# A change to a kernel

A Trainium2 kernel in raw Bass. Each change is traced through the code before it is run; then its result is given, and at the end why.

## The inputs

From the reference program:

~~~python
kernel_name = 'mk_conv_seq_d2_conv_nchw384_r4_2826e3'
~~~

The reference program's inputs, by name, type and shape:

~~~text
x: float32 [16, 96, 56, 56]
L0_conv_dw_w: float32 [96, 1, 7, 7]
L0_conv_dw_b: float32 [96]
L0_conv_ln_w: float32 [96]
L0_conv_ln_b: float32 [96]
L0_conv_w1: float32 [96, 384]
L0_conv_b1: float32 [384]
L0_conv_grn_gamma: float32 [384]
L0_conv_grn_beta: float32 [384]
L0_conv_w2: float32 [384, 96]
L0_conv_b2: float32 [96]
L1_conv_weight: float32 [96, 1, 3, 3]
L1_conv_bias: float32 [96]
~~~

## The kernel

This version passes the check below. Parts that the changes do not touch are left out, as marked.

~~~python
from contextlib import ExitStack
import numpy as np
import concourse.bass as bass
from concourse import mybir
ALU = mybir.AluOpType
ACT = mybir.ActivationFunctionType
AX = mybir.AxisListType
F32 = mybir.dt.float32
F32R = mybir.dt.float32r
BF16 = mybir.dt.bfloat16
I32 = mybir.dt.int32
U32 = mybir.dt.uint32
NIMG, C, H, W = 16, 96, 56, 56
HID = 4 * C
HW = H * W
PAIR = 2 * W
NPAIR = H // 2
JP = NPAIR + 1
CB = 4
RUN = 4 * W
NRUN = H // 4
CR = CB * NRUN
CM = 2 * CR
NI2 = NIMG // 2
IG = 4
G = NIMG // IG
NBATCH = C // CB
NBODY = NBATCH // 2
HALO = 2
SLOTS = NPAIR + 2 * HALO
NPIX = NIMG * NPAIR
NCOL = NIMG * JP
LSTEP = 64
TW = 2 * LSTEP
LPAD = LSTEP
CH = 448
NCH = HW // CH
MT = HID // 128
FIX = 65536.0
AHEAD = ((0, 1), (2,), (3,), ())
LN_EPS = 1e-6
GRN_EPS = 1e-6
SQ_SPLIT = 4
SQ_WIDE = SQ_SPLIT * CH
Z_USES = ((NCH + 1) // 2, NCH // 2)
LEAD = 2
def need(eng, sem, value):
    if isinstance(value, int) and value <= 0:
        return
    eng.wait_ge(sem, value)
def forwards(v, n):
    (part, (bank, _), (step, _)) = v.ap
    return bass.AP(tensor=v.tensor, offset=v.offset + LSTEP - 1,
                   ap=[part, [LSTEP, n], [bank, 2], [-1, W]])
def z_slot(p, t):
    return 2 * p + t % 2
def build(nc, x, dw_w, dw_b, ln_w, ln_b, w1, b1, grn_gamma, grn_beta, w2, b2, cw, cb, out):
    y_dram = nc.dram_tensor("y_scratch", (NIMG, C, H, W), F32)
    z_dram = nc.dram_tensor("z_scratch", (NIMG, C, H, W), F32)
    st_dram = nc.dram_tensor("stats_scratch", (NIMG, HW), F32)
    KA, KC = 4, 2
    lines_a = nc.dram_tensor("lines_a", (LPAD + C * TW * KA + TW + LPAD,), F32)
    lines_c = nc.dram_tensor("lines_c", (LPAD + C * TW * KC + TW + LPAD,), F32)
    with ExitStack() as ctx:
        def sb(name, shape, dt=F32):
            return ctx.enter_context(nc.sbuf_tensor(name, shape, dt))
        def sem(name):
            return ctx.enter_context(nc.semaphore(name))
        ident = sb("ident", [128, 128])
        ones = sb("ones", [128, 128])
# ... lines 71 to 77 left out
        b1t = sb("b1t", [128, MT])
        b1g = sb("b1g", [128, MT])
        w2r = sb("w2r", [128, MT, C])
        w2s = sb("w2s", [128, 2, MT, C])
        gam = sb("gam", [128, MT])
        bet = sb("bet", [128, MT])
        lnw = sb("lnw", [C, 1])
        lnb = sb("lnb", [C, 1])
        b2c = sb("b2c", [C, 1])
        cvec = sb("cvec", [C, 1])
# ... lines 88 to 95 left out
        ARENA, ARENA_R = 28672, 18816
# ... lines 97 to 99 left out
            def __init__(self, region, limit):
                self.region, self.limit, self.at = region, limit, 0
            def __call__(self, parts, *dims):
                size = int(np.prod(dims))
                v = self.region[0:parts, self.at:self.at + size]
                self.at += size
                assert self.at <= self.limit, self.at
                if len(dims) > 1:
                    names = "abcdef"[:len(dims)]
                    v = v.rearrange(f"p ({' '.join(names)}) -> p {' '.join(names)}",
                                    **{n: d for n, d in zip(names[1:], dims[1:])})
                return v
        conv, conv_r = Carve(arena, ARENA), Carve(arena_r, ARENA_R)
        xin = conv(CM, 2, NI2, RUN)
        toep = conv(PAIR, 2, CB, KA * TW)
        toep_h = conv_r(PAIR, 2, CB, KA * TW)
        toep_l = conv_r(PAIR, 2, CB, KA * TW)
        xt_h = conv_r(PAIR, 2, CB, SLOTS, NIMG)
        xt_l = conv_r(PAIR, 2, CB, SLOTS, NIMG)
        yt = conv(TW, 2, NI2, 2, 2, CB * NRUN)
        ost = conv(CM, 2, NI2, RUN)
        mean = conv(TW, NPIX)
        m2 = conv(TW, NPIX)
        dev = conv(TW, NPIX)
        dsq = conv(TW, 2, NPIX)
# ... lines 125 to 134 left out
        la = conv(C, KA * TW)
        lc = conv(C, KC * TW)
        w1r = conv(C, HID)
        w1g = conv(C, HID)
        zrow = conv(1, TW + LPAD)
        bq = [conv(TW, C) for _ in range(3)]
        mlp, mlp_r = Carve(arena, ARENA), Carve(arena_r, ARENA_R)
        yraw = mlp_r(C, 2, HW).bitcast(F32)
        rb = mlp_r(C, 2, HW).bitcast(F32)
        yh = mlp_r(C, HW)
# ... lines 145 to 151 left out
        BANK = 512
        psum = ctx.enter_context(nc.psum_tensor("psum", [128, 8, BANK], F32))
        bank = [psum[:, i, :] for i in range(8)]
        p_in, p_conv = bank[0:2], bank[2:4]
        p_back = [psum[:, 4:6, :], psum[:, 6:8, :]]
        p_stat = psum[:, 0:2, :]
        p_h, p_o = bank[0:3], bank[6:8]
        vt = [b[0:C, 0:CH] for b in bank[3:5]]
# ... lines 160 to 166 left out
        halo = sem("halo")
        lines_made = sem("lines_made")
# ... lines 169 to 172 left out
        stages = {k: {n: sem(f"{k}_{n}") for n in ("x0", "x1", "t0", "t1", "st0", "st1", "th", "tl", "tin", "xh", "xt",
                                                   "conv", "yt", "back", "out")} for k in "ac"}
        wel = sem("wel")
        m2_done = sem("m2_done")
        var_ready = sem("var_ready")
        root_ready = sem("root_ready")
        stat_in = sem("stat_in")
# ... lines 180 to 182 left out
        y_in = [sem("y_in0"), sem("y_in1")]
        x_in = [sem(f"x_in{t}") for t in range(NCH)]
        r_in = [sem("r_in0"), sem("r_in1")]
        r_first = sem("r_first")
        scale_done = sem("scale_done")
        yh_ready = sem("yh_ready")
        yn_ready = sem("yn_ready")
        xc_ready = sem("xc_ready")
# ... lines 191 to 202 left out
        z_ready = sem("z_ready")
        z_out = [sem(f"z_out{i}") for i in range(4)]
        def tile_group(v, p, s, h):
            return v[:, p, :, HALO + h:HALO + NPAIR:2, IG * s:IG * s + IG].rearrange("p c m i -> p i c m")
        def bank_group(s, h):
            return p_in[s % 2][0:PAIR, IG * CR * h:IG * CR * (h + 1)].rearrange("p (i c m) -> p i c m", i=IG, c=CB)
        def rows_group(p, s):
            i = IG // 2 * s
            return ost[:, p, i:i + IG // 2, :].rearrange("p i (n r w) -> p (i n) r w", r=2, w=W)
        def bodies(eng, body, peeled=1):
            for it in range(peeled):
                body(it, it == 0, False)
            with eng.Fori(peeled, NBODY - 1) as it:
                body(it, False, False)
            body(NBODY - 1, False, True)
        def steps(eng, step):
            step(0, 0)
            step(1, 1)
            step(2, 0)
            with eng.Fori(1, (NIMG - 2) // 2) as q:
                step(2 * q + 1, 1)
                step(2 * q + 2, 0)
            step(NIMG - 1, 1)
            step(NIMG, 0)
        x_v = x.rearrange("b c h w -> b c (h w)")
        y_v = y_dram.ap().rearrange("b c h w -> b c (h w)")
        z_v = z_dram.ap().rearrange("b c h w -> b c (h w)")
        out_v = out.rearrange("b c h w -> b c (h w)")
        NSMALL = 11
        block = ctx.enter_context(nc.Block())
        @block.sync
        def _(sp):
            def load_rows(S, src, b, s):
                rows_of = src.rearrange("(i g) c (m t) -> g (c m) i t", g=2, t=RUN)
                for g in range(2):
                    sp.dma_start(xin[CR * g:CR * g + CR, s, :, :], rows_of[g][bass.ds(b * CR, CR)]).then_inc(S[f"x{s}"], 16)
            sp.dma_start(wa, dw_w.rearrange("c o h w -> c (o h w)")).then_inc(dw_in, 16)
            load_rows(stages["a"], x_v, 0, 0)
            for dst, src in ((wc, cw.rearrange("c o h w -> c (o h w)")),
# ... lines 242 to 249 left out
                             (lnb[:, :], ln_b.rearrange("(p o) -> p o", o=1)),
                             (b2c[:, :], b2.rearrange("(p o) -> p o", o=1))):
                sp.dma_start(dst, src, allow_slow_non_contiguous=True).then_inc(small_in, 16)
            def store_lines(lines, made, kt):
                end = LPAD + C * TW * kt
                sp.dma_start(lines.ap()[LPAD:end].rearrange("(c n) -> c n", c=C), made).then_inc(lines_out, 16)
                sp.dma_start(lines.ap()[0:LPAD].rearrange("(o n) -> o n", o=1), zrow[:, 0:LPAD]).then_inc(lines_out, 16)
                sp.dma_start(lines.ap()[end:end + TW + LPAD].rearrange("(o n) -> o n", o=1), zrow).then_inc(lines_out, 16)
            sp.wait_ge(lines_made, 1)
            store_lines(lines_a, la, KA)
            sp.wait_ge(lines_out, 3 * 16)
            def load_tables(S, lines, kt, buf, b, s):
                for r in range(2):
                    shifted = bass.AP(tensor=lines, offset=b * (CB * kt * TW) + LPAD + r * LSTEP - (LSTEP - 1),
                                      ap=[[1, W], [kt * TW, CB], [1, kt * TW]])
                    sp.dma_start(buf[W * r:W * r + W, s, :, 0:kt * TW], shifted).then_inc(S[f"t{s}"], 16)
            def tables_a(b, s):
                need(sp, stages["a"]["tl"], CB * (b - 1))
                load_tables(stages["a"], lines_a, KA, toep, b, s)
            def tables_c(b, s):
                need(sp, stages["c"]["conv"], CB * (b - 1))
                load_tables(stages["c"], lines_c, KC, toep_h.bitcast(F32), b, s)
            def conv_transfers(S, src, dst, tables, ahead):
                runs_of = dst.rearrange("(i g) c (m t) -> g (c m) i t", g=2, t=RUN)
                def store(b, s):
                    sp.wait_ge(S["out"], G * b + G)
                    for g in range(2):
                        sp.dma_start(runs_of[g][bass.ds(b * CR, CR)], ost[CR * g:CR * g + CR, s, :, :]).then_inc(S[f"st{s}"], 16)
                def body(it, first, last):
                    for s in range(2):
                        b = 2 * it + s
                        if not (last and s == 1):
                            need(sp, S["tin"], G * b)
                            load_rows(S, src, b + 1, 1 - s)
                            if ahead:
                                tables(b + 1, 1 - s)
                        if not ahead:
                            tables(b, s)
                        if not (isinstance(b, int) and b < 3):
                            store(b - 3, 1 - s)
                bodies(sp, body, 2)
                for b in range(NBATCH - 3, NBATCH):
                    store(b, b % 2)
            tables_a(0, 0)
            conv_transfers(stages["a"], x_v, y_v, tables_a, True)
            sp.wait_ge(lines_made, 2)
            store_lines(lines_c, lc, KC)
            for s in range(2):
                sp.wait_ge(stages["a"][f"st{s}"], 32 * NBODY)
            sp.wait_ge(lines_out, 6 * 16)
            def load_y(i, p):
                need(sp, scale_done, NCH * (i - 1))
                sp.dma_start(yraw[:, p, :], y_v[i]).then_inc(y_in[p], 16)
            def load_stats(i, p):
                need(sp, scale_done, NCH * (i - 1))
                sp.dma_start(rb[:, p, :], st_dram.ap().rearrange("(i o) t -> i o t", o=1)[i].to_broadcast([C, HW])).then_inc(r_in[p], 16)
            def load_x(i, t):
                need(sp, v_ready, NCH * (i - 1) + t + 1)
                sp.dma_start(xr[:, CH * t:CH * t + CH], x_v[i][:, CH * t:CH * t + CH]).then_inc(x_in[t], 16)
            def store_z(i, p, t):
                sp.wait_ge(z_ready, NCH * i + t + 1)
                sp.dma_start(z_v[i][:, CH * t:CH * t + CH], zt[:, z_slot(p, t), :]).then_inc(z_out[z_slot(p, t)], 16)
            def step(i, p, more_y=True, more_x=True):
                if more_y:
                    load_y(i + 2, p)
                    load_stats(i + 2, p)
                for t in range(NCH):
                    store_z(i - 1, 1 - p, t)
                    if more_x:
                        load_x(i, t)
            load_y(0, 0)
            sp.wait_ge(r_in[0], 16)
            load_y(1, 1)
            for t in range(NCH):
                load_x(0, t)
            load_y(2, 0)
            load_stats(2, 0)
            step(1, 1)
            step(2, 0)
            with sp.Fori(1, (NIMG - 4) // 2) as q:
# ... lines 330 to 337 left out
            load_rows(stages["c"], z_v, 0, 0)
            sp.wait_ge(halo, 2)
            conv_transfers(stages["c"], z_v, out_v, tables_c, False)
            for s in range(2):
                sp.wait_ge(stages["c"][f"st{s}"], 32 * NBODY)
        @block.gpsimd
        def _(pool):
            pool.memset(ident[:, :], 0.0).then_inc(prep, 1)
            pool.iota(rk[:, :].bitcast(I32), pattern=[[1, C]], base=1, channel_multiplier=0).then_inc(prep, 1)
            pool.memset(ones[:, :], 1.0).then_inc(consts, 1)
            pool.memset(halves[:, :], 0.5).then_inc(prep, 1)
            pool.wait_ge(prep, 3)
            pool.affine_select(out=ident[:, :], in_=ident[:, :], compare_op=ALU.not_equal, fill=1.0,
                               base=0, pattern=[[-1, 128]], channel_multiplier=1).then_inc(consts, 1)
            pool.wait_ge(consts, 2)
            A = stages["a"]
            pool.wait_ge(halo, 1)
            def table_low(b, s, p):
                pool.wait_ge(A["th"], CB * b + s + 1)
                need(pool, A["conv"], CB * (b - 2) + s + 1)
                pool.tensor_tensor(toep_l[:, p, s, :], toep[:, p, s, :], toep_h[:, p, s, :].bitcast(F32), ALU.subtract).then_inc(A["tl"], 1)
            for s in range(CB):
                table_low(0, s, 0)
            def add(it, first, last):
                for k in range(2 * CB):
                    p, s = divmod(k, CB)
                    b = 2 * it + p
                    n = CB * b + s
                    if not (last and p == 1):
                        for q in AHEAD[s]:
                            table_low(b + 1, q, 1 - p)
                    pool.wait_ge(wel, 3 * n + 3)
                    need(pool, m2_done, n)
                    pool.tensor_tensor(m2, m2, dsq[:, k % 2, :], ALU.add).then_inc(m2_done, 1)
            bodies(pool, add)
            pool.wait_ge(stages["a"]["conv"], C)
            def low(i, p, t):
                n = NCH * i + t
                pool.wait_ge(yh_ready, n + 1)
                need(pool, h_done, MT * (n + 1 - NCH))
                pool.tensor_tensor(yl[:, CH * t:CH * t + CH], ct[:, (t + p) % 2, :], yh[:, CH * t:CH * t + CH].bitcast(F32),
                                   ALU.subtract).then_inc(yn_ready, 1)
            def step(i, p):
                fixed = isinstance(i, int)
                for t in range(NCH):
                    if t == NCH - 1 and not (fixed and i == NIMG):
                        pool.wait_ge(ss_ready, i + 1)
                        pool.tensor_tensor(gx[:, :], ss3[:, :], halves[:, :], ALU.pow).then_inc(gx_ready, 1)
                    if not (fixed and i >= NIMG - 1):
                        low(i + 1, 1 - p, t)
            for t in range(NCH):
                low(0, 0, t)
            steps(pool, step)
        @block.tensor
        def _(pe):
            pe.wait_ge(consts, 2)
            def bias_products():
                pe.wait_ge(small_in, 16 * NSMALL)
                pe.wait_ge(w1_made, 1)
                for t in range(MT):
                    nc.tensor.matmul(bank[6][:, t:t + 1], w1r[:, 128 * t:128 * t + 128], lnb[:, :], start=True, stop=True)
                nc.tensor.matmul(bank[6][0:C, LSTEP:LSTEP + HID], ones[0:C, 0:C], w1g, start=True, stop=True)
                for t in range(MT):
                    mm = nc.tensor.matmul(bank[7][0:C, 0:1], w2r[:, t, :], bet[:, t:t + 1], start=(t == 0), stop=(t == MT - 1))
                mm.then_inc(b1_mm, 1)
            def conv_stage(S, kt, slot0, parts, between=None):
                def tin(b, s, p):
                    n = G * b + s
                    if s == 0:
                        pe.wait_ge(S[f"x{p}"], 16 * (b - p) + 32)
                    need(pe, S["xt"], n - 1)
                    for h in range(2):
                        for i in range(IG // 2):
                            at = CM * (IG // 2 * h + i)
                            mm = nc.tensor.transpose(p_in[s % 2][0:PAIR, at:at + CM],
                                                     xin[:, p, IG // 2 * s + i, PAIR * h:PAIR * h + PAIR], ident[0:CM, 0:CM])
                    mm.then_inc(S["tin"], 1)
                def convolve(b, s, p, then_back):
                    n = CB * b + s
                    if s == 0:
                        if S is stages["a"]:
                            pe.wait_ge(S["tl"], CB * b + CB)
                        else:
                            pe.wait_ge(S[f"t{p}"], 16 * (b - p) + 32)
                        pe.wait_ge(S["xt"], G * b + G)
                    need(pe, S["yt"], n - 1)
                    todo = [(k, w, v) for k in range(kt) for w, v in parts]
                    for n, (k, w, v) in enumerate(todo):
                        if then_back and n == len(todo) - 1:
                            back_waits(b - 1, s)
                        mm = nc.tensor.matmul(p_conv[s % 2][:, 0:NCOL], w[:, p, s, TW * k:TW * k + TW],
                                              v[:, p, s, slot0 + k:slot0 + k + JP, :].rearrange("p j i -> p (j i)"),
                                              start=(n == 0), stop=(n == len(todo) - 1))
                    mm.then_inc(S["conv"], 1)
                def back_waits(b, s):
                    if s == 0:
                        pe.wait_ge(S["yt"], CB * b + CB)
                    need(pe, S["out"], G * b + s - 1)
                    if between and isinstance(b, int) and (b, s) == (0, 1):
                        pe.wait_ge(b1_made, 2)
                def back(b, s, p):
                    for n in range(IG):
                        i, h = divmod(n, 2)
                        i += IG // 2 * s
                        for r in range(2):
                            q = LSTEP * (1 - r)
                            mm = nc.tensor.transpose(p_back[s % 2][0:CM, 1 - r, LSTEP * n:LSTEP * n + LSTEP],
                                                     yt[q:q + LSTEP, p, i, (h + 1 - r) % 2].rearrange("p g m -> p (g m)"),
                                                     ident[q:q + LSTEP, q:q + LSTEP])
                    mm.then_inc(S["back"], 1)
                for s in range(G):
                    tin(0, s, 0)
                def body(it, first, last):
                    for p in range(2):
                        b = 2 * it + p
                        if between and first and p == 1:
                            between()
                        for s in range(G):
                            if not (last and p == 1):
                                for q in AHEAD[s]:
                                    tin(b + 1, q, 1 - p)
                            convolve(b, s, p, not (first and p == 0))
                            if not (first and p == 0):
                                back(b - 1, s, 1 - p)
# ... lines 462 to 465 left out
            conv_stage(stages["a"], KA, 0, ((toep_h, xt_h), (toep_h, xt_l), (toep_l, xt_h)), bias_products)
            pe.wait_ge(stages["a"]["out"], C)
            pe.wait_ge(stat_in, 1)
            for g in range(G):
# ... lines 470 to 474 left out
            def up(i, p, t):
                pe.wait_ge(yn_ready, NCH * i + t + 1)
                for m in range(MT):
                    need(pe, gelu_done, MT * (NCH * i + t) + m + 1 - MT)
                    w, cols = slice(128 * m, 128 * m + 128), slice(CH * t, CH * t + CH)
                    nc.tensor.matmul(p_h[m][:, 0:CH], w1h[:, w], yh[:, cols], start=True, stop=False)
                    nc.tensor.matmul(p_h[m][:, 0:CH], w1h[:, w], yl[:, cols], start=False, stop=False)
                    nc.tensor.matmul(p_h[m][:, 0:CH], w1l[:, w], yh[:, cols], start=False, stop=True).then_inc(h_done, 1)
            def down(i, p, t):
                if t == 0:
                    pe.wait_ge(w2_ready, i + 1)
                need(pe, v_ready, NCH * i + t - 1)
                k = (t + p) % 2
                for m in range(MT):
                    mm = nc.tensor.matmul(p_o[k][0:C, 0:CH], w2s[:, p, m, :], hid[:, p, m, CH * t:CH * t + CH],
                                          start=(m == 0), stop=(m == MT - 1))
                mm.then_inc(o_done, 1)
            def step(i, p):
                fixed = isinstance(i, int)
                head, tail = fixed and i == 0, fixed and i == NIMG
                for t in range(NCH + LEAD):
                    if t < NCH and not tail:
                        up(i, p, t)
                    if t == 0 and not head:
                        pe.wait_ge(gx_ready, i)
                        need(pe, v_ready, NCH * (i - 1) - 1)
                        nc.tensor.matmul(p_grn[1 - p], ones[:, :], gx[:, :], start=True, stop=True).then_inc(gsum_done, 1)
                    if t >= LEAD and not head:
                        down(i - 1, 1 - p, t - LEAD)
# ... lines 504 to 507 left out
        def _(act):
            act.wait_ge(small_in, 16 * NSMALL)
            act.wait_ge(halo, 1)
            def conv_stage(S, bias, scale, rows_too):
                def xt_copy(b, s, p):
                    act.wait_ge(S["tin"], G * b + s + 1)
                    if s == 0:
                        need(act, S["conv"], CB * (b - 1))
                    for h in range(2):
                        ins = nc.scalar.activation(tile_group(xt_h, p, s, h), bank_group(s, h), ACT.Identity)
                    ins.then_inc(S["xh"], 1)
                def yt_copy(b, s, p):
                    n = CB * b + s
                    act.wait_ge(S["conv"], n + 1)
                    if s == 0:
                        need(act, S["back"], G * (b - 1))
                    if S is stages["a"]:
                        need(act, wel, 3 * (n - 2 * CB) + 1)
                    cols = p_conv[s % 2][:, 0:NCOL].rearrange("p (j i g) -> p i g j", i=NI2, g=2)
                    to = yt[:, p].rearrange("p i q g (c m) -> p q i g c m", c=CB)[:, :, :, :, s, :]
                    for part, q, shift in ((slice(0, TW), 1, 0), (slice(0, LSTEP), 0, 0), (slice(LSTEP, TW), 0, 1)):
                        j = q + 2 * shift
                        ins = nc.scalar.activation(to[part, q], cols[part, :, :, j:j + 2 * NRUN - 1:2], ACT.Identity,
                                                   bias=bias[part, bass.ds(n, 1)], scale=scale)
                    ins.then_inc(S["yt"], 1)
                def out_copy(b, s, p):
                    act.wait_ge(S["back"], G * b + s + 1)
                    if s == 0:
                        need(act, S[f"st{p}"], 16 * (b - p))
                    nc.scalar.activation(rows_group(p, s), forwards(p_back[s % 2][0:CM], IG), ACT.Identity).then_inc(S["out"], 1)
                def table_high(b, s, p):
                    if s == 0:
                        act.wait_ge(S[f"t{p}"], 16 * (b - p) + 32)
                    need(act, S["conv"], CB * (b - 2) + s + 1)
                    nc.scalar.activation(toep_h[:, p, s, :], toep[:, p, s, :], ACT.Identity).then_inc(S["th"], 1)
                for s in range(G):
                    xt_copy(0, s, 0)
                if rows_too:
                    for s in range(CB):
                        table_high(0, s, 0)
                def body(it, first, last):
                    for p in range(2):
                        b = 2 * it + p
                        for s in range(G):
                            if not (last and p == 1):
                                for q in AHEAD[s]:
                                    xt_copy(b + 1, q, 1 - p)
                                    if rows_too:
                                        table_high(b + 1, q, 1 - p)
                            yt_copy(b, s, p)
                            if rows_too and not (first and p == 0):
                                out_copy(b - 1, s, 1 - p)
                bodies(act, body)
                if rows_too:
                    for s in range(G):
                        out_copy(NBATCH - 1, s, 1)
            conv_stage(stages["a"], bias_a, 1.0, True)
            def squares(i, p, m, part):
                t0, t1 = ((0, SQ_SPLIT), (SQ_SPLIT, NCH))[part]
                act.wait_ge(gelu_done, MT * (NCH * i + t1 - 1) + m + 1)
                need(act, sq_act, 2 * MT * i + MT * part + m)
                nc.scalar.activation(sqd[:, 0:CH * (t1 - t0)], hid[:, p, m, CH * t0:CH * t1], ACT.Square,
                                     accum_out=ss[:, p, m, part:part + 1]).then_inc(sq_act, 1)
            def with_constant(i, t):
                cols = slice(CH * t, CH * t + CH)
                act.wait_ge(x_in[t], 16 * i + 16)
                nc.scalar.activation(xr[:, cols], xr[:, cols], ACT.Identity, bias=cvec[:, 0:1], scale=FIX).then_inc(xc_ready, 1)
# ... lines 575 to 584 left out
            def step(i, p):
                fixed = isinstance(i, int)
                tail = fixed and i == NIMG
                need(act, o_done, NCH * (i - 1))
                for t in range(NCH):
                    if not (fixed and i == 0):
                        with_constant(i - 1, t)
                    if tail:
                        continue
                    for m in range(MT):
                        n = MT * (NCH * i + t) + m
                        act.wait_ge(h_done, n + 1)
                        nc.scalar.activation(hid[:, p, m, CH * t:CH * t + CH], p_h[m][:, 0:CH], ACT.Gelu, bias=b1g[:, m:m + 1]).then_inc(gelu_done, 1)
                    if SQ_SPLIT <= t:
                        squares(i, p, t - SQ_SPLIT, 0)
                if not tail:
                    for m in range(MT):
                        squares(i, p, m, 1)
# ... lines 603 to 606 left out
        def _(dve):
            chain = [0]
            def link(ins):
                chain[0] += 1
                ins.then_inc(dve_chain, 1)
                dve.wait_ge(dve_chain, chain[0])
            def clear_halos():
                for v in (xt_h, xt_l):
                    for slots in (slice(0, HALO), slice(HALO + NPAIR, SLOTS)):
                        ins = dve.memset(v[:, :, :, slots, :].bitcast(F32), 0.0)
                return ins
# ... lines 618 to 635 left out
            def setup():
# ... lines 637 to 651 left out
                        at = (dy + 1) * LSTEP + dx - 1
                        ins = dve.tensor_copy(lc[:, at:at + 1], wc3[:, 3 * dy + dx:3 * dy + dx + 1])
                link(ins)
                dve.sem_inc(lines_made, 1)
                link(dve.tensor_scalar(bq[1], bq[0], FIX, FIX * 32767.0, ALU.mult, ALU.min))
                link(dve.tensor_scalar(bq[1], bq[1], -FIX * 32768.0, None, ALU.max))
                link(dve.tensor_copy(bq[2].bitcast(I32), bq[1]))
# ... lines 659 to 661 left out
                link(dve.tensor_tensor(bias_c[:, :], bq[1], bq[0], ALU.add))
                dve.tensor_scalar(w1g, w1r, lnw[:, 0:1], None, ALU.mult).then_inc(w1_made, 1)
            def finish_setup():
                dve.wait_ge(b1_mm, 1)
                dve.tensor_tensor(b1g[:, :], bank[6][:, 0:MT], b1t[:, :], ALU.add)
                link(dve.scalar_tensor_tensor(out=w1g, in0=bank[6][0:C, LSTEP:LSTEP + HID], scalar=-1.0 / C, in1=w1g, op0=ALU.mult, op1=ALU.add))
                link(dve.tensor_copy(w1h[:, :], w1g))
                dve.tensor_tensor(w1l[:, :], w1g, w1h[:, :].bitcast(F32), ALU.subtract).then_inc(b1_made, 1)
                link(dve.tensor_tensor(cvec[:, :], bank[7][0:C, 0:1], b2c[:, :], ALU.add))
                dve.tensor_scalar(cvec[:, :], cvec[:, :], FIX, None, ALU.mult).then_inc(b1_made, 1)
            A = stages["a"]
            def runs(v):
                return v.rearrange("p (a m) -> p a m", m=NRUN)
            def low_part(S, b, s, p):
                n = G * b + s
                dve.wait_ge(S["xh"], n + 1)
                for h in range(2):
                    ins = dve.tensor_tensor(tile_group(xt_l, p, s, h), bank_group(s, h), tile_group(xt_h, p, s, h).bitcast(F32), ALU.subtract)
                ins.then_inc(S["xt"], 1)
            def conv_stage(S, update, first_thing=None, between=None):
                for s in range(G):
                    low_part(S, 0, s, 0)
                if first_thing:
                    first_thing()
                def body(it, first, last):
                    for p in range(2):
                        b = 2 * it + p
                        if between and first and p == 1:
                            between()
                        for s in range(G):
                            if not (last and p == 1):
                                for q in AHEAD[s]:
                                    low_part(S, b + 1, q, 1 - p)
                            update(b, s, p)
                bodies(dve, body)
            def update(b, s, p):
                n = CB * b + s
                dve.wait_ge(A["yt"], n + 1)
                need(dve, wel, 3 * n)
                dve.tensor_tensor(runs(dev), yt[:, p].rearrange("p i q g (c m) -> p (i q g) c m", c=CB)[:, :, s], runs(mean), ALU.subtract).then_inc(wel, 1)
                dve.wait_ge(wel, 3 * n + 1)
                dve.scalar_tensor_tensor(out=mean, in0=dev, scalar=rk[:, bass.ds(n, 1)], in1=mean, op0=ALU.mult, op1=ALU.add).then_inc(wel, 1)
                need(dve, m2_done, n - 1)
                dve.scalar_tensor_tensor(out=dsq[:, s % 2, :], in0=dev, scalar=ck[:, bass.ds(n, 1)], in1=dev, op0=ALU.mult, op1=ALU.mult).then_inc(wel, 1)
            conv_stage(A, update, setup, finish_setup)
            dve.wait_ge(wel, 3 * C)
            dve.wait_ge(m2_done, C)
            dve.tensor_scalar(var, m2, 1.0 / C, LN_EPS, ALU.mult, ALU.add).then_inc(var_ready, 1)
            def in_order(to, v):
                to = to.rearrange("p (i g m h) -> p h i g m", i=NI2, g=2, h=2)
                v = v.rearrange("p (i q g m) -> p q i g m", i=NI2, q=2, g=2)
                for second in range(2):
                    part = slice(LSTEP * second, LSTEP * second + LSTEP)
                    for h in range(2):
                        ins = dve.tensor_copy(to[part, h], v[part, (h + second) % 2])
                return ins
# ... lines 718 to 724 left out
            dve.wait_ge(stat_t, 1)
            dve.tensor_copy(res1.rearrange("p (g h w) -> p g h w", g=G, h=2), forwards(p_stat[0:IG * NPAIR], G)).then_inc(stat_rows, 1)
            def scale(i, p, t):
                if t == 0:
                    dve.wait_ge(y_in[p], 8 * (i - p) + 16)
                if isinstance(i, int) and i == 0:
                    if t == 0:
                        dve.wait_ge(r_first, 16)
                    else:
                        dve.wait_ge(r_in[0], 16)
                elif t == 0:
                    dve.wait_ge(r_in[p], 8 * (i - p) + 16)
                need(dve, yn_ready, NCH * i + t - 1)
                k = (t + p) % 2
                dve.tensor_tensor(ct[:, k, :], yraw[:, p, CH * t:CH * t + CH], rb[:, p, CH * t:CH * t + CH], ALU.mult).then_inc(scale_done, 1)
            def high(i, p, t):
                dve.wait_ge(scale_done, NCH * i + t + 1)
                need(dve, h_done, MT * (NCH * (i - 1) + t + 1))
                dve.tensor_copy(yh[:, CH * t:CH * t + CH], ct[:, (t + p) % 2, :]).then_inc(yh_ready, 1)
            def normalise(i, p, t):
                for stage in (scale, high):
                    stage(i, p, t)
            def grn_sums(i, p):
                dve.wait_ge(sq_act, 2 * MT * (i + 1))
                dve.tensor_reduce(ss3[:, :], ss[:, p, :, :], AX.X, ALU.add).then_inc(ss_ready, 1)
            def grn_scale(i, p):
                n = 5 * i
                dve.wait_ge(gsum_done, i + 1)
                dve.tensor_reduce(gsum[:, :], p_grn[p], AX.X, ALU.add).then_inc(grn_step, 1)
                dve.wait_ge(grn_step, n + 1)
                dve.tensor_scalar(gden[:, :], gsum[:, :], 1.0 / HID, GRN_EPS, ALU.mult, ALU.add).then_inc(grn_step, 1)
                dve.wait_ge(grn_step, n + 2)
                dve.reciprocal(grec[:, :], gden[:, :]).then_inc(grn_step, 1)
# ... lines 758 to 765 left out
            def residual(i, p, t):
                n = NCH * i + t
                dve.wait_ge(o_done, n + 1)
                dve.wait_ge(xc_ready, n + 1)
                dve.tensor_tensor(vt[(t + p) % 2], xr[:, CH * t:CH * t + CH], p_o[(t + p) % 2][0:C, 0:CH], ALU.add).then_inc(v_ready, 1)
            def nearest(i, p, t):
                k = (t + p) % 2
                dve.wait_ge(v_ready, NCH * i + t + 1)
                dve.tensor_scalar(rt[:, k, :], vt[k], -FIX * 32768.0, FIX * 32767.0, ALU.max, ALU.min).then_inc(r_ready, 1)
            def above(i, p, t):
                k = (t + p) % 2
                dve.wait_ge(r_ready, NCH * i + t + 1)
                dve.tensor_tensor(dt, vt[k], rt[:, k, :], ALU.subtract).then_inc(d_ready, 1)
            def floor_of(i, p, t):
                k = (t + p) % 2
                dve.wait_ge(d_ready, NCH * i + t + 1)
                need(dve, z_out[z_slot(p, t)], 8 * Z_USES[t % 2] * (i - p) + 16 * (t // 2))
                dve.scalar_tensor_tensor(out=zt[:, z_slot(p, t), :], in0=dt, scalar=0.0, in1=rt[:, k, :],
                                         op0=ALU.is_lt, op1=ALU.subtract).then_inc(z_ready, 1)
            def step(i, p):
                fixed = isinstance(i, int)
                head, tail = fixed and i == 0, fixed and i == NIMG
                ahead = not (fixed and i >= NIMG - 1)
                if head:
                    for t in range(1, NCH):
                        normalise(0, 0, t)
                    for t in range(NCH):
                        if t == NCH - 1:
                            grn_sums(i, p)
                        normalise(1, 1, t)
                    return
                grn_scale(i - 1, 1 - p)
                if not (fixed and i == 1):
                    for stage in (residual, nearest, above, floor_of):
                        stage(i - 2, p, NCH - 1)
                for t in range(NCH):
                    if t == NCH - 1 and not tail:
                        grn_sums(i, p)
                    for norm, rnd in ((scale, residual), (high, nearest), (None, above), (None, floor_of)):
                        if norm and ahead:
                            norm(i + 1, 1 - p, t)
                        if t > 0:
                            rnd(i - 1, 1 - p, t - 1)
                if tail:
                    for stage in (residual, nearest, above, floor_of):
                        stage(i - 1, 1 - p, NCH - 1)
# ... lines 812 to 817 left out
            S = stages["c"]
            def out_copy(b, s, p):
                dve.wait_ge(S["back"], G * b + s + 1)
                if s == 0:
                    need(dve, S[f"st{p}"], 16 * (b - p))
                dve.tensor_copy(rows_group(p, s), forwards(p_back[s % 2][0:CM], IG)).then_inc(S["out"], 1)
            def last_batch(b, s, p):
                if not (isinstance(b, int) and b == 0):
                    out_copy(b - 1, s, 1 - p)
# ... lines 827 to 829 left out
_INS = ["x", "L0_conv_dw_w", "L0_conv_dw_b", "L0_conv_ln_w", "L0_conv_ln_b", "L0_conv_w1", "L0_conv_b1",
        "L0_conv_grn_gamma", "L0_conv_grn_beta", "L0_conv_w2", "L0_conv_b2", "L1_conv_weight", "L1_conv_bias"]
def kernel(**inputs):
# ... lines 833 to 838 left out
    for name in _INS:
        a = _np.ascontiguousarray(inputs[name])
        arrays[f"in_{name}_dram"] = a
        args.append(nc.dram_tensor(f"in_{name}_dram", a.shape, _mybir.dt.from_np(a.dtype), kind="ExternalInput").ap())
    args.append(nc.dram_tensor("out_0_dram", (NIMG, C, H, W), F32, kind="ExternalOutput").ap())
# ... lines 844 to 847 left out
~~~

## The check

Each version is built for the chip and then run in the instruction-level simulator with its race detector on. The run must end, and the outputs must be finite and agree with the reference within bounds. A version can fail by a data race, a semaphore race, a deadlock, NaN or inf, wrong values, a read of memory that it has not written, or a refusal by the build. The simulator fills memory that was never written with NaN and refuses most reads of bytes that still belong to an earlier tile. The race detector takes semaphore waits and drains, with what follows from them, as order. Queue order serves between TensorE's matmuls and transposes, except in the row-tile case below; on another engine it does not order a compute instruction's write after an earlier compute instruction's read, whatever the distance. It also counts as data races, when nothing orders them, two engines on one PSUM bank and 32-partition quadrant, reads included; two matmuls from different row tiles of one tiling mode into one bank and quadrant; and two Pool instructions in which different Q7 cores both read or both write the same 16 partitions, the cores being counted from each operand's start partition. A wait on an engine's compute instruction covers its earlier compute instructions. Most reads of SBUF or PSUM bytes last written under another tensor's name are refused, padding included.

## Change 1, to the kernel above

~~~diff
--- before.py
+++ after.py
@@ -60,7 +60,7 @@
     st_dram = nc.dram_tensor("stats_scratch", (NIMG, HW), F32)
     KA, KC = 4, 2
     lines_a = nc.dram_tensor("lines_a", (LPAD + C * TW * KA + TW + LPAD,), F32)
-    lines_c = nc.dram_tensor("lines_c", (LPAD + C * TW * KC + TW + LPAD,), F32)
+    lines_c = nc.dram_tensor("lines_c", (LPAD + C * TW * KC + TW + LPAD,), BF16)
     with ExitStack() as ctx:
         def sb(name, shape, dt=F32):
             return ctx.enter_context(nc.sbuf_tensor(name, shape, dt))
@@ -118,7 +118,6 @@
         xt_l = conv_r(PAIR, 2, CB, SLOTS, NIMG)
         yt = conv(TW, 2, NI2, 2, 2, CB * NRUN)
         ost = conv(CM, 2, NI2, RUN)
-        mean = conv(TW, NPIX)
         m2 = conv(TW, NPIX)
         dev = conv(TW, NPIX)
         dsq = conv(TW, 2, NPIX)
@@ -136,8 +135,10 @@
         lc = conv(C, KC * TW)
         w1r = conv(C, HID)
         w1g = conv(C, HID)
+        lcb = conv(C, KC * TW // 2).bitcast(BF16)
         zrow = conv(1, TW + LPAD)
         bq = [conv(TW, C) for _ in range(3)]
+        toep_b = toep[:, 0, 0:2].rearrange("p c n -> p (c n)").bitcast(BF16).rearrange("p (s c n) -> p s c n", s=2, c=CB)
         mlp, mlp_r = Carve(arena, ARENA), Carve(arena_r, ARENA_R)
         yraw = mlp_r(C, 2, HW).bitcast(F32)
         rb = mlp_r(C, 2, HW).bitcast(F32)
@@ -153,7 +154,8 @@
         psum = ctx.enter_context(nc.psum_tensor("psum", [128, 8, BANK], F32))
         bank = [psum[:, i, :] for i in range(8)]
         p_in, p_conv = bank[0:2], bank[2:4]
-        p_back = [psum[:, 4:6, :], psum[:, 6:8, :]]
+        p_back = {"a": [psum[:, 4:6, :]], "c": [psum[:, 4:6, :], psum[:, 6:8, :]]}
+        mean = bank[6][:, 0:NPIX]
         p_stat = psum[:, 0:2, :]
         p_h, p_o = bank[0:3], bank[6:8]
         vt = [b[0:C, 0:CH] for b in bank[3:5]]
@@ -173,6 +175,7 @@
         stages = {k: {n: sem(f"{k}_{n}") for n in ("x0", "x1", "t0", "t1", "st0", "st1", "th", "tl", "tin", "xh", "xt",
                                                    "conv", "yt", "back", "out")} for k in "ac"}
         wel = sem("wel")
+        tables_turn = sem("tables_turn")
         m2_done = sem("m2_done")
         var_ready = sem("var_ready")
         root_ready = sem("root_ready")
@@ -203,9 +206,9 @@
         z_ready = sem("z_ready")
         z_out = [sem(f"z_out{i}") for i in range(4)]
         def tile_group(v, p, s, h):
-            return v[:, p, :, HALO + h:HALO + NPAIR:2, IG * s:IG * s + IG].rearrange("p c m i -> p i c m")
+            return v[:, p, :, HALO + h:HALO + NPAIR:2, IG * s:IG * s + IG]
         def bank_group(s, h):
-            return p_in[s % 2][0:PAIR, IG * CR * h:IG * CR * (h + 1)].rearrange("p (i c m) -> p i c m", i=IG, c=CB)
+            return p_in[s % 2][0:PAIR, IG * CR * h:IG * CR * (h + 1)].rearrange("p (i c m) -> p c m i", i=IG, c=CB)
         def rows_group(p, s):
             i = IG // 2 * s
             return ost[:, p, i:i + IG // 2, :].rearrange("p i (n r w) -> p (i n) r w", r=2, w=W)
@@ -250,13 +253,13 @@
                              (lnb[:, :], ln_b.rearrange("(p o) -> p o", o=1)),
                              (b2c[:, :], b2.rearrange("(p o) -> p o", o=1))):
                 sp.dma_start(dst, src, allow_slow_non_contiguous=True).then_inc(small_in, 16)
-            def store_lines(lines, made, kt):
+            def store_lines(lines, made, zrow, kt):
                 end = LPAD + C * TW * kt
                 sp.dma_start(lines.ap()[LPAD:end].rearrange("(c n) -> c n", c=C), made).then_inc(lines_out, 16)
                 sp.dma_start(lines.ap()[0:LPAD].rearrange("(o n) -> o n", o=1), zrow[:, 0:LPAD]).then_inc(lines_out, 16)
                 sp.dma_start(lines.ap()[end:end + TW + LPAD].rearrange("(o n) -> o n", o=1), zrow).then_inc(lines_out, 16)
             sp.wait_ge(lines_made, 1)
-            store_lines(lines_a, la, KA)
+            store_lines(lines_a, la, zrow, KA)
             sp.wait_ge(lines_out, 3 * 16)
             def load_tables(S, lines, kt, buf, b, s):
                 for r in range(2):
@@ -267,8 +270,8 @@
                 need(sp, stages["a"]["tl"], CB * (b - 1))
                 load_tables(stages["a"], lines_a, KA, toep, b, s)
             def tables_c(b, s):
-                need(sp, stages["c"]["conv"], CB * (b - 1))
-                load_tables(stages["c"], lines_c, KC, toep_h.bitcast(F32), b, s)
+                need(sp, stages["c"]["th"], b - 1)
+                load_tables(stages["c"], lines_c, KC, toep_b, b, s)
             def conv_transfers(S, src, dst, tables, ahead):
                 runs_of = dst.rearrange("(i g) c (m t) -> g (c m) i t", g=2, t=RUN)
                 def store(b, s):
@@ -293,16 +296,17 @@
             tables_a(0, 0)
             conv_transfers(stages["a"], x_v, y_v, tables_a, True)
             sp.wait_ge(lines_made, 2)
-            store_lines(lines_c, lc, KC)
+            store_lines(lines_c, lcb, zrow.bitcast(BF16)[:, 0:TW + LPAD], KC)
             for s in range(2):
                 sp.wait_ge(stages["a"][f"st{s}"], 32 * NBODY)
             sp.wait_ge(lines_out, 6 * 16)
             def load_y(i, p):
-                need(sp, scale_done, NCH * (i - 1))
                 sp.dma_start(yraw[:, p, :], y_v[i]).then_inc(y_in[p], 16)
-            def load_stats(i, p):
-                need(sp, scale_done, NCH * (i - 1))
-                sp.dma_start(rb[:, p, :], st_dram.ap().rearrange("(i o) t -> i o t", o=1)[i].to_broadcast([C, HW])).then_inc(r_in[p], 16)
+            def load_next(i, p, t):
+                need(sp, scale_done, NCH * (i - 2) + t + 1)
+                cols = slice(CH * t, CH * t + CH)
+                sp.dma_start(yraw[:, p, cols], y_v[i][:, cols]).then_inc(y_in[p], 16)
+                sp.dma_start(rb[:, p, cols], st_dram.ap().rearrange("(i o) t -> i o t", o=1)[i][:, cols].to_broadcast([C, CH])).then_inc(r_in[p], 16)
             def load_x(i, t):
                 need(sp, v_ready, NCH * (i - 1) + t + 1)
                 sp.dma_start(xr[:, CH * t:CH * t + CH], x_v[i][:, CH * t:CH * t + CH]).then_inc(x_in[t], 16)
@@ -310,10 +314,9 @@
                 sp.wait_ge(z_ready, NCH * i + t + 1)
                 sp.dma_start(z_v[i][:, CH * t:CH * t + CH], zt[:, z_slot(p, t), :]).then_inc(z_out[z_slot(p, t)], 16)
             def step(i, p, more_y=True, more_x=True):
-                if more_y:
-                    load_y(i + 2, p)
-                    load_stats(i + 2, p)
                 for t in range(NCH):
+                    if more_y:
+                        load_next(i + 2, p, t)
                     store_z(i - 1, 1 - p, t)
                     if more_x:
                         load_x(i, t)
@@ -322,8 +325,8 @@
             load_y(1, 1)
             for t in range(NCH):
                 load_x(0, t)
-            load_y(2, 0)
-            load_stats(2, 0)
+            for t in range(NCH):
+                load_next(2, 0, t)
             step(1, 1)
             step(2, 0)
             with sp.Fori(1, (NIMG - 4) // 2) as q:
@@ -388,6 +391,16 @@
             for t in range(NCH):
                 low(0, 0, t)
             steps(pool, step)
+            S = stages["c"]
+            def tables(it, first, last):
+                for p in range(2):
+                    b = 2 * it + p
+                    pool.wait_ge(S[f"t{p}"], 16 * (b - p) + 32)
+                    need(pool, S["conv"], CB * (b - 1))
+                    pool.sem_inc(tables_turn, 1)
+                    pool.wait_ge(halo, 2)
+                    pool.tensor_copy(toep_h[:, p, :, 0:KC * TW], toep_b[:, p]).then_inc(S["th"], 1)
+            bodies(pool, tables)
         @block.tensor
         def _(pe):
             pe.wait_ge(consts, 2)
@@ -395,10 +408,10 @@
                 pe.wait_ge(small_in, 16 * NSMALL)
                 pe.wait_ge(w1_made, 1)
                 for t in range(MT):
-                    nc.tensor.matmul(bank[6][:, t:t + 1], w1r[:, 128 * t:128 * t + 128], lnb[:, :], start=True, stop=True)
-                nc.tensor.matmul(bank[6][0:C, LSTEP:LSTEP + HID], ones[0:C, 0:C], w1g, start=True, stop=True)
+                    nc.tensor.matmul(bank[7][:, t:t + 1], w1r[:, 128 * t:128 * t + 128], lnb[:, :], start=True, stop=True)
+                nc.tensor.matmul(bank[7][0:C, LSTEP:LSTEP + HID], ones[0:C, 0:C], w1g, start=True, stop=True)
                 for t in range(MT):
-                    mm = nc.tensor.matmul(bank[7][0:C, 0:1], w2r[:, t, :], bet[:, t:t + 1], start=(t == 0), stop=(t == MT - 1))
+                    mm = nc.tensor.matmul(bank[7][0:C, 8:9], w2r[:, t, :], bet[:, t:t + 1], start=(t == 0), stop=(t == MT - 1))
                 mm.then_inc(b1_mm, 1)
             def conv_stage(S, kt, slot0, parts, between=None):
                 def tin(b, s, p):
@@ -418,7 +431,7 @@
                         if S is stages["a"]:
                             pe.wait_ge(S["tl"], CB * b + CB)
                         else:
-                            pe.wait_ge(S[f"t{p}"], 16 * (b - p) + 32)
+                            pe.wait_ge(S["th"], b + 1)
                         pe.wait_ge(S["xt"], G * b + G)
                     need(pe, S["yt"], n - 1)
                     todo = [(k, w, v) for k in range(kt) for w, v in parts]
@@ -429,10 +442,11 @@
                                               v[:, p, s, slot0 + k:slot0 + k + JP, :].rearrange("p j i -> p (j i)"),
                                               start=(n == 0), stop=(n == len(todo) - 1))
                     mm.then_inc(S["conv"], 1)
+                outs = p_back["a" if S is stages["a"] else "c"]
                 def back_waits(b, s):
                     if s == 0:
                         pe.wait_ge(S["yt"], CB * b + CB)
-                    need(pe, S["out"], G * b + s - 1)
+                    need(pe, S["out"], G * b + s + 1 - len(outs))
                     if between and isinstance(b, int) and (b, s) == (0, 1):
                         pe.wait_ge(b1_made, 2)
                 def back(b, s, p):
@@ -441,7 +455,7 @@
                         i += IG // 2 * s
                         for r in range(2):
                             q = LSTEP * (1 - r)
-                            mm = nc.tensor.transpose(p_back[s % 2][0:CM, 1 - r, LSTEP * n:LSTEP * n + LSTEP],
+                            mm = nc.tensor.transpose(outs[s % len(outs)][0:CM, 1 - r, LSTEP * n:LSTEP * n + LSTEP],
                                                      yt[q:q + LSTEP, p, i, (h + 1 - r) % 2].rearrange("p g m -> p (g m)"),
                                                      ident[q:q + LSTEP, q:q + LSTEP])
                     mm.then_inc(S["back"], 1)
@@ -530,11 +544,12 @@
                         ins = nc.scalar.activation(to[part, q], cols[part, :, :, j:j + 2 * NRUN - 1:2], ACT.Identity,
                                                    bias=bias[part, bass.ds(n, 1)], scale=scale)
                     ins.then_inc(S["yt"], 1)
+                outs = p_back["a" if S is stages["a"] else "c"]
                 def out_copy(b, s, p):
                     act.wait_ge(S["back"], G * b + s + 1)
                     if s == 0:
                         need(act, S[f"st{p}"], 16 * (b - p))
-                    nc.scalar.activation(rows_group(p, s), forwards(p_back[s % 2][0:CM], IG), ACT.Identity).then_inc(S["out"], 1)
+                    nc.scalar.activation(rows_group(p, s), forwards(outs[s % len(outs)][0:CM], IG), ACT.Identity).then_inc(S["out"], 1)
                 def table_high(b, s, p):
                     if s == 0:
                         act.wait_ge(S[f"t{p}"], 16 * (b - p) + 32)
@@ -652,7 +667,7 @@
                         at = (dy + 1) * LSTEP + dx - 1
                         ins = dve.tensor_copy(lc[:, at:at + 1], wc3[:, 3 * dy + dx:3 * dy + dx + 1])
                 link(ins)
-                dve.sem_inc(lines_made, 1)
+                dve.tensor_copy(lcb, lc).then_inc(lines_made, 1)
                 link(dve.tensor_scalar(bq[1], bq[0], FIX, FIX * 32767.0, ALU.mult, ALU.min))
                 link(dve.tensor_scalar(bq[1], bq[1], -FIX * 32768.0, None, ALU.max))
                 link(dve.tensor_copy(bq[2].bitcast(I32), bq[1]))
@@ -663,11 +678,11 @@
                 dve.tensor_scalar(w1g, w1r, lnw[:, 0:1], None, ALU.mult).then_inc(w1_made, 1)
             def finish_setup():
                 dve.wait_ge(b1_mm, 1)
-                dve.tensor_tensor(b1g[:, :], bank[6][:, 0:MT], b1t[:, :], ALU.add)
-                link(dve.scalar_tensor_tensor(out=w1g, in0=bank[6][0:C, LSTEP:LSTEP + HID], scalar=-1.0 / C, in1=w1g, op0=ALU.mult, op1=ALU.add))
+                dve.tensor_tensor(b1g[:, :], bank[7][:, 0:MT], b1t[:, :], ALU.add)
+                link(dve.scalar_tensor_tensor(out=w1g, in0=bank[7][0:C, LSTEP:LSTEP + HID], scalar=-1.0 / C, in1=w1g, op0=ALU.mult, op1=ALU.add))
                 link(dve.tensor_copy(w1h[:, :], w1g))
                 dve.tensor_tensor(w1l[:, :], w1g, w1h[:, :].bitcast(F32), ALU.subtract).then_inc(b1_made, 1)
-                link(dve.tensor_tensor(cvec[:, :], bank[7][0:C, 0:1], b2c[:, :], ALU.add))
+                link(dve.tensor_tensor(cvec[:, :], bank[7][0:C, 8:9], b2c[:, :], ALU.add))
                 dve.tensor_scalar(cvec[:, :], cvec[:, :], FIX, None, ALU.mult).then_inc(b1_made, 1)
             A = stages["a"]
             def runs(v):
@@ -725,15 +740,17 @@
             dve.wait_ge(stat_t, 1)
             dve.tensor_copy(res1.rearrange("p (g h w) -> p g h w", g=G, h=2), forwards(p_stat[0:IG * NPAIR], G)).then_inc(stat_rows, 1)
             def scale(i, p, t):
-                if t == 0:
-                    dve.wait_ge(y_in[p], 8 * (i - p) + 16)
-                if isinstance(i, int) and i == 0:
+                if isinstance(i, int) and i < 2:
                     if t == 0:
+                        dve.wait_ge(y_in[p], 16)
+                    if i == 0 and t == 0:
                         dve.wait_ge(r_first, 16)
                     else:
-                        dve.wait_ge(r_in[0], 16)
-                elif t == 0:
-                    dve.wait_ge(r_in[p], 8 * (i - p) + 16)
+                        dve.wait_ge(r_in[p], 16)
+                else:
+                    landed = 8 * NCH * (i - p) - 16 * NCH + 16 + 16 * t + 16
+                    dve.wait_ge(y_in[p], landed)
+                    dve.wait_ge(r_in[p], landed)
                 need(dve, yn_ready, NCH * i + t - 1)
                 k = (t + p) % 2
                 dve.tensor_tensor(ct[:, k, :], yraw[:, p, CH * t:CH * t + CH], rb[:, p, CH * t:CH * t + CH], ALU.mult).then_inc(scale_done, 1)
@@ -820,7 +837,7 @@
                 dve.wait_ge(S["back"], G * b + s + 1)
                 if s == 0:
                     need(dve, S[f"st{p}"], 16 * (b - p))
-                dve.tensor_copy(rows_group(p, s), forwards(p_back[s % 2][0:CM], IG)).then_inc(S["out"], 1)
+                dve.tensor_copy(rows_group(p, s), forwards(p_back["c"][s % 2][0:CM], IG)).then_inc(S["out"], 1)
             def last_batch(b, s, p):
                 if not (isinstance(b, int) and b == 0):
                     out_copy(b - 1, s, 1 - p)
~~~

### Trace

**Step 1. The hunks, in order.**
- `lines_c` becomes BF16 DRAM.
- `mean` (448 words) leaves `arena`, and later carves shift down.
- `lcb` (128 words, 256 bf16) and `toep_b` (a bf16 view of `toep[:, 0, 0:2]`) appear.
- `p_back` is banks 4-5 only for "a" and 4-5/6-7 for "c"; `mean` is `bank[6][:, 0:448]`.
- `tables_turn` is a new semaphore.
- `tile_group` and `bank_group` change dimension order.
- `store_lines` takes `zrow`; `tables_c` waits on `th` and loads `toep_b`.
- `load_y` loses its wait; `load_stats` is replaced by per-chunk `load_next` on `y_in[p]`, `r_in[p]`; the callers change.
- Pool gains the stage c `tables` loop.
- Bias products move to bank 7, columns 0-3, 8 and 64-447.
- PE waits `th` in stage c; `outs` selects the back banks; the back wait becomes `G*b+s+1-len(outs)`; the ACT and DVE out copies follow.
- DVE makes `lcb`, `finish_setup` reads bank 7, and `scale` waits per chunk.

**Step 2. Table shapes.** `toep[:, 0, 0:2]` is 2*512 = 1024 words, so 2048 bf16, and 2*4*256 = 2048. `lcb` holds 256 = KC*TW. `zrow.bitcast(BF16)` has 384 elements, of which 192 are taken. The AP into `lines_c` counts elements, so the dtype change leaves its offsets valid. All sizes agree. The arena sum falls by 448 and grows by 128.

**Step 3. Making and storing `lcb`.** `link(ins)` waits for the last copy into `lc`, then `dve.tensor_copy(lcb, lc).then_inc(lines_made, 1)`. SP waits `lines_made` 2 before reading `lcb`. Ordered. Are bf16 weights accurate enough? The lines preparing `wc3` are left out, so the loss cannot be fixed; at worst it is about 2^-9 relative per weight.

**Step 4. Stage c tables.** `tables_c(b)` waits `th` >= b-1. For b = 2 that is 1, so Pool has copied batch 0 out of slot 0. Pool for b = 2 waits `t0` >= 64 (four DMAs, all of them), then `conv` >= 4, so batch 0's weights are consumed. For b = 23, p = 1: `t1` >= 384, matching 12 uses of 32. PE waits `th` >= b+1. For b = 0, SP loads after `halo` 2 and Pool waits `halo` 2. `tables_turn` is only incremented. Pool reads and writes SBUF only. No cycle: SP for b = 1 needs `th` >= 0.

**Step 5. `mean` in bank 6.** 448 fp32 fit 512. DVE's subtract reads `yt` in SBUF and `mean` in PSUM, one PSUM input. The update reads `dev` from SBUF and writes fp32 back to PSUM, legal. Does another engine touch bank 6 in stage a? `p_in` is 0-1, `p_conv` 2-3, back 4-5, bias products 7. None printed does. Pool adds only `m2` and `dsq`. The first write of `mean` is in left-out lines.

**Step 6. One back pair in stage a.** PE before back(0,1) waits `out` >= 1, i.e. ACT has copied (0,0). Back(1,0) waits `out` >= 4. A middle case, back(5,2), waits 22, the copy of (5,1). ACT issues `out_copy(b-1, s-1)` before `yt_copy(b, s)`, needing back(b-1, s-1), already issued, and, when s-1 is 0, the earlier store from that `ost` slot. Does PE then stall in a ring? The wait precedes the last matmul of `convolve(b, s)`, and the ACT copy it names does not depend on that matmul. The ring is open. Some stage tail lines are left out.

**Step 7. Bias products in bank 7.** The four single-column products and the wide one are single groups. The column 8 group runs last, four matmuls with one start and nothing between. The Trainium skill's PSUM page says a start clears bits, not data, so earlier results survive. DVE reads after `b1_mm`.

**Step 8. Reordered views.** `tile_group` yields p, c, m, i and `bank_group` now yields p, c, m, i from storage (i c m). Sizes 4, 14, 4 match on both sides; ACT and DVE use the same pair.

**Step 9. The removed waits.** `load_y` is now called for images 0 and 1 only, where the old need was nonpositive. `load_next(i, p, t)` waits `scale_done` >= 7*(i-2)+t+1. For i = 2, t = 0 that is 1: chunk 0 of image 0 was read. For i = 15, t = 6 it is 98 = 7*13+7. The overwrite is ordered.

**Step 10. The arithmetic of `landed`.** i = 2, p = 0, t = 0: 112-112+16+0+16 = 32. `y_in[0]` holds 16 from image 0 plus 16 from chunk 0. t = 6: 128 = 16+112. i = 4, t = 0: 144 = 128+16. i = 15, p = 1, t = 6: 784-112+16+96+16 = 800, which is 16+7*112. Totals agree, so no deadlock.

**Step 11. Whose increments make 32?** SP runs `for t in range(NCH): load_next(2, 0, t)`. Each waits only for image 0's `scale_done` 1 to 7, never for an earlier load to land. All seven `y_in[0]` DMAs may be in flight together, as may the seven on `r_in[0]`. DVE then waits `y_in[0]` >= 32 for chunk 0. The skill's DMA page states that a DMA posts its 16 as separate +1s from engines that finish independently, that completion is not FIFO per issuing engine, and that two in-flight DMAs sharing one semaphore can fill each other's count. So 32 can be met by, say, 12 from chunk 0 and 4 from chunk 1.

Does another wait close this? `load_next(2, 0, 1)` needs `scale_done` 2, from image 0, independent of chunk 0 of image 2 landing. DVE reaches `scale(2, 0, 0)` in its step 1, after image 1's normalising; nothing there awaits the new loads. On SP, `store_z` follows only in `step(1, 1)`, and it too names no `y_in`. The question stays open and becomes a fault.

**Step 12. Middle trips.** In `step(i)`, `load_next(i+2, p, t)` and its successor are separated by `store_z(i-1, ., t)`, which waits `z_ready`, not the loads. The wait for the last chunk alone is a full total; the six before it are intermediate. By contrast `x_in[t]` has one semaphore per chunk, and `z_out` slots refill only after their store landed. Nothing equivalent covers `y_in` and `r_in`.

**Step 13. Weighing.** Tables, PSUM moves, views and back waits hold as printed. Bf16 weights leave a small doubt that comes only at the comparison. The intermediate `y_in[p]`/`r_in[p]` waits can be met by different in-flight DMAs, from image 2 on, structurally on every schedule. It also leaves the `ct` multiply unordered with the chunk's write, but the semaphore itself is the likelier first report. A semaphore race is forecast.

Verdict before the run: it fails with a semaphore race (chance of passing: 12 in 100).

### Result

The version failed with a semaphore race.

~~~text
SemaphoreRace: DVE (I-5732) waits for semaphore $150 y_in0 >= 32, which can be met by SP (I-244) (incremented it to 32) and also by SP (I-262) (incremented it to 128): on hardware the wait may pass after either.
~~~

## Trying a fix

Step 11 names this fault: `y_in0 >= 32` is image 2's first-chunk wait, while I-262 brings the same semaphore to 128 after seven loads. `r_in` has the same slip. Separate semaphores per slot and chunk keep the chunked loads and make each awaited total complete.

~~~diff
--- before.py
+++ after.py
@@ -185,4 +185,5 @@
         stat_out = sem("stat_out")
         y_in = [sem("y_in0"), sem("y_in1")]
+        next_in = [[sem(f"next_in{p}_{t}") for t in range(NCH)] for p in range(2)]
         x_in = [sem(f"x_in{t}") for t in range(NCH)]
         r_in = [sem("r_in0"), sem("r_in1")]
@@ -306,6 +307,6 @@
                 need(sp, scale_done, NCH * (i - 2) + t + 1)
                 cols = slice(CH * t, CH * t + CH)
-                sp.dma_start(yraw[:, p, cols], y_v[i][:, cols]).then_inc(y_in[p], 16)
-                sp.dma_start(rb[:, p, cols], st_dram.ap().rearrange("(i o) t -> i o t", o=1)[i][:, cols].to_broadcast([C, CH])).then_inc(r_in[p], 16)
+                sp.dma_start(yraw[:, p, cols], y_v[i][:, cols]).then_inc(next_in[p][t], 16)
+                sp.dma_start(rb[:, p, cols], st_dram.ap().rearrange("(i o) t -> i o t", o=1)[i][:, cols].to_broadcast([C, CH])).then_inc(next_in[p][t], 16)
             def load_x(i, t):
                 need(sp, v_ready, NCH * (i - 1) + t + 1)
@@ -749,7 +750,5 @@
                         dve.wait_ge(r_in[p], 16)
                 else:
-                    landed = 8 * NCH * (i - p) - 16 * NCH + 16 + 16 * t + 16
-                    dve.wait_ge(y_in[p], landed)
-                    dve.wait_ge(r_in[p], landed)
+                    dve.wait_ge(next_in[p][t], 16 * (i - p))
                 need(dve, yn_ready, NCH * i + t - 1)
                 k = (t + p) % 2
~~~

Each chunk pair adds 32, and `16 * (i - p)` is 32 for images 2 and 3, then 64 for images 4 and 5. The next pair waits for `scale_done`, hence after the counted wait. Sharing by y and r is safe because both must land. Fourteen semaphores are added, which should fit. Remaining risks are bf16 accuracy and faults in the table or PSUM moves hidden by this one. Chance of passing: 73 in 100.

The patched version passed the check.

The run confirms that the patched version has none of the failures the check looks for, the bf16 and table or PSUM risks of the forecast included; it was not run on a chip. The patch cures the fault, since both sets of partial-total waits are gone. The chunked loads and their overlap stay; the price is fourteen semaphores. `y_in` and `r_in` still serve images 0 and 1, with full totals. No hunk was tested alone.

## Why change 1 failed

The rule that decides the case is from the Trainium skill's DMA page: a DMA's 16 is up to sixteen separate engine completions, so two DMAs in flight on one semaphore can fill each other's count.

Before the change `load_y` brought a whole image in one DMA, and its `need(sp, scale_done, NCH * (i - 1))` held it until the slot's earlier image had landed and been scaled. Each awaited total was therefore complete.

A chip could be harmed too: the page reports stale partitions measured on trn2 in this pattern. This kernel on a chip: not run.

The trace in hindsight. The verdict before the run was right, and steps 10 and 11 decided it. Step 12's claim that the last chunk's wait is a full total holds: image 4's loads come after `store_z(0, 0, 6)`, whose `z_ready` 7 DVE gives only after `scale(2, 0, 6)`. Steps 3, 5 and 6 leaned on left-out lines (`wc3`, the first write of `mean`, the stage tail). Steps 1 and 7 miscount the bias products: `MT` is 384 / 128 = 3, so the single-column products are three, in columns 0-2, and the column 8 group has three matmuls. Step 3's bound is too small: bf16 keeps eight significant bits, so rounding costs up to 2^-8 relative per weight. None of these slips bears on the verdict. The patched version keeps the bf16 tables, `mean` in bank 6 and the single back pair, so the simulator's check accepts them together. Step 13's unordered `ct` multiply is the same fault and is gone in the patched version.

To carry over. When one load is split into chunks that keep the old shared semaphore, check whether anything makes chunk t land before chunk t+1 is issued; if not, a wait for a partial total can be met by the wrong DMA, though every final total adds up.
